# A change to a kernel

A Trainium2 kernel in raw Bass. Each change is traced through the code before it is run; then its result is given, and at the end why.

## The inputs

The reference program's inputs, by name, type and shape:

~~~text
x: float32 [3125, 256]
src: int32 [50000]
dst: int32 [50000]
edge_attr_16: float32 [50000, 16]
edge_type_3: int32 [50000]
node_type_6: int32 [3125]
L0_gnn_Wk: float32 [6, 256, 256]
L0_gnn_bk: float32 [6, 256]
L0_gnn_Wq: float32 [6, 256, 256]
L0_gnn_bq: float32 [6, 256]
L0_gnn_Wv: float32 [6, 256, 256]
L0_gnn_bv: float32 [6, 256]
L0_gnn_relation_pri: float32 [3, 8]
L0_gnn_Wa: float32 [3, 32, 32]
L0_gnn_Wm: float32 [3, 32, 32]
L0_gnn_ln_g: float32 [256]
L0_gnn_ln_b: float32 [256]
L0_mix_Wqkv: float32 [768, 256]
L0_mix_ln1_g: float32 [256]
L0_mix_ln1_b: float32 [256]
L0_mix_W1: float32 [256, 256]
L0_mix_b1: float32 [256]
L0_mix_W2: float32 [256, 256]
L0_mix_b2: float32 [256]
L0_mix_ln2_g: float32 [256]
L0_mix_ln2_b: float32 [256]
L0_ffn_attention_mask: float32 [8, 1, 1, 128]
L0_ffn_wr: float32 [256, 1]
L0_ffn_br: float32 [1]
L0_ffn_w1: float32 [256, 1024]
L0_ffn_b1: float32 [1024]
L0_ffn_w2: float32 [1024, 256]
L0_ffn_b2: float32 [256]
~~~

## The kernel

This version passes the check below. Parts that the changes do not touch are left out, as marked.

~~~python
from contextlib import ExitStack
import numpy as np
import concourse.bass as bass
import concourse.mybir as mybir
F32 = mybir.dt.float32
I32 = mybir.dt.int32
BF16 = mybir.dt.bfloat16
ALU = mybir.AluOpType
ACT = mybir.ActivationFunctionType
AX = mybir.AxisListType.X
RMAX = bass.bass_isa.ReduceOp.max
ds = bass.ds
P = 128
N, D = 3125, 256
C = D // P
H, DK = 8, 32
NTY, ETY = 6, 3
TH = ETY * H
NT = -(-N // P)
NP = NT * P
LAST = N - (NT - 1) * P
NS = (N + NTY * (P - 1)) // P
E = 50000
EG = 4
BT = 2 * EG
NB = -(-E // (P * BT))
ET = NB * BT
NG = ET // EG
NHG = 2 * NG
RING = 6
QRING = 4
WN = 21
KW = WN * ETY
NPASS = -(-N // (2 * WN))
ERAW = -(-ET // P)
UN, CG = 6, 3
NU = -(-NG // UN)
NCK = -(-NG // CG)
RW = 2 * WN
CR = CG * RW
HW = NHG // 2
# ... lines 42 to 48 stand in the diff
EPS_LN, EPS_ATTN = 1e-5, 1e-6
# ... lines 50 to 56 stand in the diff
    def scratch(name, shape, dt=F32):
        return nc.dram_tensor(name, shape, dt, kind="Internal").ap()
    kv_d = scratch("kv_scratch", (NP + NS * P, 2 * D))
    q_d = scratch("q_scratch", (NP + NS * P, ETY * D))
    xn_d = scratch("xn_scratch", (NP, D))
    mix_d = scratch("mix_scratch", (NP, D))
    agg_d = scratch("agg_scratch", (AR, D))
    v_d = scratch("edge_v_scratch", (NB, P, BT * D))
    x_d = a["x"]
    q_rows = q_d.rearrange("n (t d) -> (n t) d", d=D)
    with ExitStack() as ctx:
        def sb(name, shape, dt=F32):
            return ctx.enter_context(nc.sbuf_tensor(name, shape, dt))
        class Arena:
            def __init__(self, name, size):
                self.t, self.size, self.at = sb(name, [P, size]), size, 0
            def reset(self, at=0):
                self.at = at
            def take(self, *shape):
                n = int(np.prod(shape))
                v = self.t[:, self.at:self.at + n]
                self.at += n
                assert self.at <= self.size, self.at
                if len(shape) == 2:
                    return v.rearrange("p (a b) -> p a b", b=shape[1])
                if len(shape) == 3:
                    return v.rearrange("p (a b c) -> p a b c", b=shape[1], c=shape[2])
                if len(shape) == 4:
                    return v.rearrange("p (a b c d) -> p a b c d", b=shape[1], c=shape[2], d=shape[3])
                return v
        ident = sb("ident", [P, P])
        identb = sb("identb", [P, P], BF16)
        ones = sb("ones", [P, P])
        wqT = sb("wqT", [P, C, D])
        w1T = sb("w1T", [P, C, D])
        w2T = sb("w2T", [P, C, D])
        vec_names = ["L0_gnn_ln_g", "L0_gnn_ln_b", "L0_mix_ln2_g", "L0_mix_ln2_b", "L0_mix_b2", "L0_ffn_b2",
                     "L0_mix_ln1_g", "L0_mix_ln1_b"]
        vecs = {n: sb("v_" + n, [P, D]) for n in vec_names}
        wr = sb("wr", [P, D])
# ... lines 97 to 116 left out
        w_all = sb("w_all", [P, NT])
# ... lines 118 to 123 left out
        rows = rows_1[:, :, 0:D]
# ... lines 125 to 272 left out
        ga, xn = big.take(GR, D), big.take(GR, D)
        gb = big.take(3, D)
        x3 = big.take(XR, D)
        xo2 = big.take(D)
        fh = big.take(2, FJ, GT * P)
        sm3, mv3, rs3 = big.take(3, 6), big.take(3, 2), big.take(3, 2)
        sm4, mv4, rs4 = big.take(3, 6), big.take(3, 2), big.take(3, 2)
# ... lines 280 to 340 left out
        def at_least(eng, event, count):
            if count > 0:
                eng.wait_ge(event, count)
# ... lines 344 to 351 left out
        def type_marks(c, dve, in_t, tmp):
            for t in range(ETY):
                c(dve.scalar_tensor_tensor(tmp, typf[:, :], float(t), in_t, ALU.is_equal, ALU.mult))
                c(dve.tensor_scalar(mask3[:, :, t], tmp, 1.0, -BIG, ALU.subtract, ALU.mult))
# ... lines 356 to 371 left out
        xn_done, T_ps, cols_done, k_ps, min_done, exp_done, kf_done, acc_done = (
            sem(n) for n in ("xn", "xT_ps", "cols", "k_ps", "kmin", "kexp", "kf", "acc"))
# ... lines 374 to 388 left out
        with nc.Block() as block:
            @block.sync
            def _(sp):
# ... lines 392 to 397 left out
                for j in range(5):
                    n = 5 if j < 4 else 4
                    sp.dma_start(rows[:, 5 * j:5 * j + n, :],
# ... lines 401 to 403 left out
                sp.dma_start(rows[0:LAST, NT - 1, :], x_d[(NT - 1) * P:N, :]).then_inc(s_x, 16)
# ... lines 405 to 426 left out
                for name in mix_vecs:
                    sp.dma_start(vecs[name][:, :], a[name].rearrange("(r d) -> r d", r=1).to_broadcast([P, D])
# ... lines 429 to 441 left out
                for t in range(ETY):
                    sp.dma_start(q_d[N:NP, t * D:(t + 1) * D], rows[LAST:P, NT - 1, :]).then_inc(s_padst, 16)
# ... lines 444 to 449 left out
                def keep_mix(t):
# ... lines 451 to 453 left out
                    if t.t == 2:
                        for name in late_vecs:
                            sp.dma_start(vecs[name][:, :], a[name].rearrange("(r d) -> r d", r=1).to_broadcast([P, D])
                                         ).then_inc(s_late, 16)
                        sp.dma_start(wr[:, :], a["L0_ffn_wr"].rearrange("(r d) o -> r (d o)", r=1).to_broadcast([P, D])
# ... lines 459 to 469 left out
            def _(pool):
# ... lines 471 to 474 left out
                pool.memset(rows[:, NT - 1, :], 0.0).then_inc(s_clear, 1)
# ... lines 476 to 558 left out
                def gained(t):
                    if t is None:
                        return
                    if t.t == 0:
                        pool.wait_ge(s_pri, 1)
                    seen(pool, m_xh, t)
                    seen(pool, m_c, t.at(-3))
                    pool.tensor_tensor(x1g[:, t.t % 3, :], xh[:, t.k, :], vecs["L0_mix_ln1_g"][:, :], ALU.mult).then_inc(m_xg, 1)
# ... lines 567 to 570 left out
                for s in range(NS + 1):
                    t, m = Tile(s // 2, s % 2, NS), Tile(s // 2, s % 2, NT)
                    roots(m.at(-5), m_c, m_r2, 1)
                    gained(m.at(-2))
# ... lines 575 to 582 left out
            def _(act):
                def normalise(t):
# ... lines 585 to 588 left out
                    act.activation(rows[:, t, :], rows[:, t, :], ACT.Identity, bias=nmr_all[:, t:t + 1],
                                   scale=rstd_all[:, t:t + 1]).then_inc(xn_done, 1)
                def store_rows(t):
                    if t >= 0 and t % 5 == 4:
                        act.wait_ge(xn_done, t + 1)
                        act.dma_start(xn_d[(t - 4) * P:(t + 1) * P, :].rearrange("(t p) d -> p t d", p=P),
                                      rows[:, t - 4:t + 1, :]).then_inc(s_xnst, 16)
# ... lines 596 to 601 left out
                for t in range(NT):
                    front(t + 1)
                    act.wait_ge(k_ps, t + 1)
                    at_least(act, exp_done, t - 1)
                    act.activation(kmin[:, t % 2, :], ps[2 + t % 2][:, 0:D], ACT.Relu, scale=-1.0).then_inc(min_done, 1)
                    at_least(act, kf_done, t - 1)
# ... lines 608 to 694 left out
            def _(pe):
# ... lines 696 to 702 left out
                def front(t):
# ... lines 704 to 706 left out
                    at_least(pe, cols_done, t - 1)
                    for ch in range(C):
                        ins = pe.transpose(ps[t % 2][:, ch * P:(ch + 1) * P], rows[:, t, ch * P:(ch + 1) * P], ident[:, :])
# ... lines 710 to 719 left out
                def turn_edges(j, turn):
                    pe.wait_ge(s_rawf, 1)
                    at_least(pe, s_edge, turn)
# ... lines 723 to 728 left out
                for t in range(NT):
# ... lines 730 to 732 left out
                    at_least(pe, kf_done, t - 1)
# ... lines 734 to 878 left out
            def _(dve):
# ... lines 880 to 890 left out
                v3 = "p (y t) -> p y t"
                dve.tensor_copy(before_ty, ps[7][:, 0:NTY * NT].rearrange(v3, y=NTY))
                dve.tensor_copy(total_ty, ps[7][:, 256:256 + NTY * NT].rearrange(v3, y=NTY))
                c(dve.tensor_copy(scan[0], ps[7][:, 256:256 + NTY * NT].rearrange(v3, y=NTY)))
                def statistics(part):
                    first, end = PARTS[part], PARTS[part + 1]
                    for t in range(first, end):
# ... lines 898 to 901 left out
                        ins = dve.bn_stats(stats[:, t, :], rows[:, t, :])
                    c(ins)
                    for t in range(first, end):
                        ins = dve.bn_aggr(mv_all[:, t, :], stats[:, t, :])
                    ins.then_inc(s_var, 1)
                def front(part):
                    dve.wait_ge(s_rstd, part + 1)
                    for t in range(PARTS[part], PARTS[part + 1]):
                        dve.tensor_scalar(rows[:, t, :], rows[:, t, :], mv_all[:, t, 0:1], rstd_all[:, t:t + 1],
                                          ALU.subtract, ALU.mult).then_inc(xn_done, 1)
                statistics(0)
                step, at = 1, 0
                while step < NT:
                    dve.tensor_copy(scan[1 - at][:, :, 0:step], scan[at][:, :, 0:step])
                    c(dve.tensor_tensor(scan[1 - at][:, :, step:NT], scan[at][:, :, step:NT], scan[at][:, :, 0:NT - step],
                                        ALU.add))
                    step, at = 2 * step, 1 - at
# ... lines 919 to 926 left out
                def positions():
                    c(dve.tensor_tensor(before_ty, before_ty, scan[at], ALU.add))
                    c(dve.tensor_tensor(before_ty, before_ty, total_ty, ALU.subtract))
# ... lines 930 to 960 left out
                def distances():
                    c(dve.tensor_tensor(halves(rel), halves(dstf[:, :]),
                                        base0.rearrange("p (g k) -> p g k", k=1).to_broadcast([P, NHG, 2]), ALU.subtract))
                    c(dve.memset(next0, -BIG))
                    c(dve.tensor_tensor(next0[:, 0:NHG - 1], base0[:, 1:NHG], base0[:, 0:NHG - 1], ALU.subtract))
# ... lines 966 to 969 left out
                def outside():
                    c(dve.tensor_tensor(rel, valid[:, :], inw, ALU.subtract))
# ... lines 972 to 985 left out
                def scaled_blocks():
                    dve.wait_ge(s_bias, 16 * N_BIAS)
                    dve.wait_ge(s_bd, 16 * (P // DK) * 2)
                    c(dve.tensor_tensor(vecs["L0_mix_ln2_b"][:, :], vecs["L0_mix_ln2_b"][:, :], vecs["L0_gnn_ln_b"][:, :],
                                        ALU.add))
                    c(dve.tensor_tensor(vecs["L0_mix_b2"][:, :], vecs["L0_mix_b2"][:, :], vecs["L0_mix_ln1_b"][:, :], ALU.add))
# ... lines 992 to 1001 left out
                for t in range(NT):
                    at_least(dve, acc_done, t - 1)
# ... lines 1004 to 1089 left out
                def attend(t):
# ... lines 1091 to 1102 left out
                    cm(dve.tensor_tensor(tx[:, t.k, :], tx[:, t.k, :], rows[:, t.t, :], ALU.add))
                    cm(dve.bn_stats(sts[:, t.k, :], tx[:, t.k, :]))
                    dve.bn_aggr(mvs[:, t.k, :], sts[:, t.k, :]).then_inc(m_tx, 1)
                def residual(t):
# ... lines 1107 to 1112 left out
                    cm(dve.tensor_tensor(x2m[:, t.k, :], x2m[:, t.k, :], vecs["L0_mix_b2"][:, :], ALU.add))
                    cm(dve.bn_stats(sts[:, 2 + t.k, :], x2m[:, t.k, :]))
                    dve.bn_aggr(mvs[:, 2 + t.k, :], sts[:, 2 + t.k, :]).then_inc(m_c, 1)
                def finish(t):
# ... lines 1117 to 1119 left out
                    cm(dve.scalar_tensor_tensor(x2m[:, t.k, :], x2m[:, t.k, :], mvs[:, 2 + t.k, 0:1], vecs["L0_mix_ln2_g"][:, :],
                                                ALU.subtract, ALU.mult))
                    seen(dve, m_xin, t, 16)
                    cm(dve.tensor_tensor(xr[:, t.k, :], xr[:, t.k, :], vecs["L0_mix_ln2_b"][:, :], ALU.add))
# ... lines 1124 to 1168 left out
            def _(sp):
                def q_window(g):
                    s, u = g % QRING, g // QRING
                    at_least(sp, qd, g - QRING + 1)
# ... lines 1173 to 1192 left out
            def _(pool):
                def rows_of(g):
                    s = g % RING
                    at_least(pool, yd, g - RING + 1)
# ... lines 1197 to 1238 left out
            def _(act):
                def distances(g):
# ... lines 1241 to 1244 left out
                    at_least(act, qd, g - 1)
                    act.wait_ge(ab, g + 1)
                    act.activation(ohT[:, g % 2, :], dist, ACT.Relu, bias=ones[:, 0:1], scale=-1.0).then_inc(oh, 1)
                def onehots(g):
# ... lines 1249 to 1253 left out
                    at_least(act, oc, g)
# ... lines 1255 to 1259 left out
                    at_least(act, yd, g - RING + 1)
# ... lines 1261 to 1263 left out
                def exponentials(b):
# ... lines 1265 to 1267 left out
                    at_least(act, zz, b - 1)
                    at_least(act, ws, b - 1)
# ... lines 1270 to 1309 left out
            def _(pe):
                def spread_keys(g):
                    if not in_range(g):
                        return
                    at_least(pe, oh, g)
# ... lines 1315 to 1320 left out
                def target_rows(g):
# ... lines 1322 to 1326 left out
                    at_least(pe, pr, g - 1)
# ... lines 1328 to 1333 left out
                def window_sums(g):
# ... lines 1335 to 1338 left out
                    at_least(pe, ue, g)
# ... lines 1340 to 1360 left out
                def turn_maxima(b):
# ... lines 1362 to 1364 left out
                    at_least(pe, mr, b)
                    pe.transpose(ps[1][:, 0:P], mx[:, b % 2, :], ident[:, :]).then_inc(mT, 1)
                def spread_maxima(b):
# ... lines 1368 to 1370 left out
                    at_least(pe, sbt, b)
# ... lines 1372 to 1409 left out
            def _(dve):
# ... lines 1411 to 1429 left out
                def mark(b):
# ... lines 1431 to 1433 left out
                    at_least(dve, exd, b - 1)
# ... lines 1435 to 1438 left out
                def maxima(b):
# ... lines 1440 to 1442 left out
                    at_least(dve, mT, b - 1)
# ... lines 1444 to 1450 left out
                def subtract(b):
# ... lines 1452 to 1455 left out
                    dve.tensor_tensor(v, v, mB_ps.rearrange("p (k j) -> p k j", k=1).to_broadcast([P, BT, TH]), ALU.subtract
# ... lines 1457 to 1481 left out
                for b in range(NB + 2):
# ... lines 1483 to 1487 left out
                    subtract(b - 1)
# ... lines 1489 to 1496 left out
                with dve.If(n > 1):
# ... lines 1498 to 1522 left out
                    dve.tensor_tensor(fb_s3, fb_s3, mB_ps.rearrange("p (e j) -> p e j", e=1).to_broadcast([P, ET, TH]),
                                      ALU.subtract).then_inc(fb_f1, 1)
# ... lines 1525 to 1539 left out
                    with dve.Fori(0, NPASS) as r:
                        for hg in range(2):
                            cw.turn(2 * r + hg, 9)
                            cw(dve.tensor_scalar(fb_f, dstf[:, :], fb_off, None, ALU.subtract))
# ... lines 1544 to 1567 left out
                            settle(dve)
        new_stage()
        vc, pc = sem("vector_step"), sem("pool_step")
        s_mneg, s_fexp, s_fz, s_fac, s_fsp, s_fspc = (sem(n) for n in (
            "maxima_negated", "factors_exp", "totals_ps", "factors", "factors_ps", "factors_ready"))
        s_index, s_base, s_baseT, s_same, s_tail, s_nodes, s_zrow, s_zst = (sem(n) for n in (
            "index_constants", "bases_float", "bases_turned", "bases_compared", "tail_rows", "node_rows", "zero_row",
            "zero_row_stored"))
        sc_first, sc_second, ck_ps, ck_kept = (sem(n) for n in (
            "scaled_first", "scaled_second", "rows_ps", "rows_kept"))
        ck_st, mix_in = pair("rows_stored"), sem("mix_in")
        s_fw, s_head, s_tails = sem("ffn_weights_in"), pair("heads_in"), pair("tails_in")
        s_total, s_totalk, s_totalst = pair("totals_ps"), pair("totals_kept"), sem("totals_stored")
        ga_in, xn_in = ([sem(f"{n}{k}") for k in range(GR)] for n in ("agg_in", "xn_in"))
        ad, st3, v3, r3, g1, gs, st4, v4, r4, x3d, rwd, gt = (sem(n) for n in (
            "with_xn", "gnn_stats", "gnn_var", "gnn_rstd", "gained", "summed", "ffn_stats", "ffn_var", "ffn_rstd",
            "xf", "row", "gate"))
        x3_T, x3_Tc, h_ps, hd, y_in, y_ok, out_ok, out_st = (sem(n) for n in (
            "xf_turned", "xf_copied", "h_ps", "h", "y_ps", "y", "out", "out_stored"))
        s_const3, s_cnt, s_tot, s_eq, s_eqsum, vsel = (sem(n) for n in (
            "select_constants", "counted", "counts_summed", "equals_marked", "equals_summed", "select_step"))
        rows, cols = rows_c, cols_c
        def unit_groups(k):
            return min(UN, NG - k * UN)
        def chunk_groups(ck):
            return min(CG, NG - ck * CG)
        def chunks_through(k):
            return min(NCK, (k + 1) * (UN // CG))
        def scale(eng, k, ch):
            n, g0 = unit_groups(k), k * UN
            return eng.tensor_tensor(stg[k % 2][:, ch, :, 0:n * RW].rearrange("p t (g m) -> p t g m", g=n),
                                     ustore[:, g0:g0 + n, ch, :].rearrange("p g (m t) -> p t g m", t=ETY),
                                     fsp[:, ch, :, g0:g0 + n].rearrange("p t (g m) -> p t g m", m=1)
                                     .to_broadcast([P, ETY, n, RW]), ALU.mult)
        def period(p):
            return range(GT * p, min(NT, GT * p + GT))
        def slot_of(p, s):
            return p * (NQ + GT) + s - (GT if p else 0)
# ... lines 1606 to 1617 stand in the diff
                sp.dma_start(rows[:, :, :], mix_d.rearrange("(t p) d -> p t d", p=P)).then_inc(mix_in, 16)
                def load_heads(part):
                    sp.dma_start(heads[0:HW, part, :],
                                 agg_d[1 + part * HW * WN:1 + (part + 1) * HW * WN, :].rearrange("(p s) d -> p s d", s=WN)[:, 0, :]
                                 ).then_inc(s_head[part], 16)
                sp.dma_start(fw1, a["L0_ffn_w1"].rearrange("(c p) f -> p c f", p=P)).then_inc(s_fw, 16)
                sp.dma_start(fw2, a["L0_ffn_w2"].rearrange("(j p) d -> p j d", p=P)).then_inc(s_fw, 16)
                sp.wait_ge(s_zrow, 1)
                sp.dma_start(agg_d[0:1, :], zrow[0:1, :]).then_inc(s_zst, 16)
                for k in range(NU):
                    sp.wait_ge(ck_kept, chunks_through(k))
                    ck0 = k * (UN // CG)
                    full = sum(1 for ck in range(ck0, chunks_through(k)) if chunk_groups(ck) == CG)
                    if full:
                        sp.dma_start(agg_d[1 + ck0 * CR:1 + (ck0 + full) * CR, :].rearrange("(c p) d -> p c d", p=CR),
                                     keep[0:CR, k % 2, 0:full, :]).then_inc(ck_st[k % 2], 16)
                    else:
                        n = chunk_groups(ck0) * RW
                        sp.dma_start(agg_d[1 + ck0 * CR:1 + ck0 * CR + n, :], keep[0:n, k % 2, 0, :]).then_inc(ck_st[k % 2], 16)
                    if k == HALF_AT + 2:
                        for i in range(2):
                            sp.wait_ge(ck_st[i], 16 * ((HALF_AT + 2 - i) // 2))
                        load_heads(0)
                for i in range(2):
                    sp.wait_ge(ck_st[i], 16 * ((NU + 1 - i) // 2))
                load_heads(1)
                def load_xn(t):
                    at_least(sp, ad, t - GR + 1)
                    sp.dma_start(xn[:, t % GR, :], xn_d[t * P:(t + 1) * P, :]).then_inc(xn_in[t % GR], 16)
                sp.wait_ge(sc_first, NU)
                sp.wait_ge(sc_second, NU)
                for t in range(GR):
                    load_xn(t)
                for m in range(2):
                    sp.wait_ge(s_totalk[m], 1)
                    sp.dma_start(agg_d[T_AT + m * HW:T_AT + (m + 1) * HW, :], total[0:HW, m, :]).then_inc(s_totalst, 16)
                sp.wait_ge(s_totalst, 32)
                for t in range(GR, NT):
                    load_xn(t)
                for t in range(NT):
                    n = P if t < NT - 1 else LAST
                    sp.wait_ge(out_ok, t + 1)
                    sp.dma_start(out[t * P:t * P + n, :], rows[0:n, t, :]).then_inc(out_st, 16)
                sp.wait_ge(out_st, 16 * NT)
            @block.gpsimd
            def _(pool):
# ... lines 1664 to 1666 left out
                pool.tensor_copy(tail_f, tail_i)
                pool.tensor_copy(node_f, node_i3).then_inc(s_index, 1)
                pool.wait_ge(s_tail, 1)
                pool.wait_ge(s_zst, 16)
                for i in range(2):
                    pool.wait_ge(ck_st[i], 16 * ((HALF_AT + 2 - i) // 2))
                def load_tails(part):
                    pool.indirect_dma_start(tails[0:HW, part, :], None, agg_d[0:1 + (T_AT - 1 if part else (HALF_AT + 1) * UN * RW), :],
                                            bass.IndirectOffsetOnAxis(ap=tail_i[0:HW, part:part + 1], axis=0)
                                            ).then_inc(s_tails[part], 16)
                load_tails(0)
                pool.wait_ge(sc_first, NU)
                pool.wait_ge(sc_second, NU)
                pool.iota(digits_i, pattern=[[1, 15]], base=1, channel_multiplier=0)
                pool.memset(flip_i, -1)
                pool.memset(top_i, -2 ** 31)
                c(pool.memset(limit, -BIG))
                c(pool.memset(tri3, 1.0))
                c(pool.affine_select(out=tri3, in_=tri3, compare_op=ALU.is_ge, fill=0.0, base=-1,
                                     pattern=[[1, P]], channel_multiplier=-1))
                pool.affine_select(out=limit, in_=limit, compare_op=ALU.is_ge, fill=BIG, base=LAST - 1,
                                   pattern=[[0, 1]], channel_multiplier=-1).then_inc(s_const3, 1)
                for i in range(2):
                    pool.wait_ge(ck_st[i], 16 * ((NU + 1 - i) // 2))
                load_tails(1)
                def gather(t):
                    if t >= NT:
                        return
                    at_least(pool, g1, t - GR + 1)
                    pool.indirect_dma_start(ga[:, t % GR, :], None, agg_d[0:AR, :],
                                            bass.IndirectOffsetOnAxis(ap=node_i3[:, t:t + 1], axis=0)
                                            ).then_inc(ga_in[t % GR], 16)
                def root(t, ready, mv, rs, done):
                    if not 0 <= t < NT:
                        return
                    pool.wait_ge(ready, t + 1)
                    pool.tensor_scalar(rs[:, t % 3, 1:2], mv[:, t % 3, 1:2], EPS_LN, None, ALU.add).then_inc(done, 1)
                    pool.wait_ge(done, 2 * t + 1)
# ... lines 1705 to 1716 stand in the diff
                act.activation(fexp[0:TH, :], mall[0:TH, :], ACT.Exp, bias=mneg[0:TH, :]).then_inc(s_fexp, 1)
                act.wait_ge(s_fsp, 1)
                for ch in range(C):
                    ins = act.activation(fsp[:, ch, :, :].rearrange("p t g -> p (t g)"), ps[1 + ch][:, 0:ETY * NG], ACT.Copy)
                ins.then_inc(s_fspc, 1)
                for ck in range(NCK):
                    k, n = ck // (UN // CG), chunk_groups(ck) * RW
                    act.wait_ge(ck_ps, ck + 1)
                    at_least(act, ck_st[k % 2], 16 * (k // 2))
                    act.activation(keep[0:n, k % 2, ck % (UN // CG), :], ps[4 + ck % 4][0:n, 0:D], ACT.Copy).then_inc(ck_kept, 1)
                act.wait_ge(s_total[0], 1)
                act.activation(total[0:HW, 0, :], ps[0][0:HW, 0:D], ACT.Copy).then_inc(s_totalk[0], 1)
                def put(t):
                    act.wait_ge(x3_T, t + 1)
                    act.activation(cols[:, :, t * P:(t + 1) * P], chunks(ps[6 + t % 2][:, 0:D]), ACT.Copy).then_inc(x3_Tc, 1)
                def puts(first, last):
                    for t in range(first, last):
                        put(t)
                    return max(first, last)
                def gelu(p, q):
                    w = len(period(p)) * P
                    at_least(act, y_in, min(NT, GT * (p - 1)))
                    act.wait_ge(h_ps, p * NQ + q + 1)
                    for j in range(FS):
                        f = q * FS + j
                        ins = act.activation(fh[:, p % 2, f, 0:w], hslot[q % 2][:, j * GT * P:j * GT * P + w],
                                             ACT.Gelu_apprx_tanh, bias=fb1[:, f:f + 1])
                    ins.then_inc(hd, 1)
                n = puts(0, GT)
                for p in range(NPER + 1):
                    if p < NPER:
                        for q in range(NQ):
                            gelu(p, q)
                            n = puts(n, turned(p, q))
                    if p > 0:
                        for t in period(p - 1):
                            n = puts(n, turned(p, NQ + t % GT))
            @block.tensor
            def _(pe):
# ... lines 1756 to 1768 left out
                for ck in range(NCK):
                    k, n, at = ck // (UN // CG), chunk_groups(ck) * RW, ck % (UN // CG) * CR
                    at_least(pe, ck_kept, ck - 3)
# ... lines 1772 to 1788 left out
                def turn(t):
                    pe.wait_ge(x3d, t + 1)
                    at_least(pe, x3_Tc, t - 1)
                    for ch in range(C):
                        ins = pe.transpose(ps[6 + t % 2][:, ch * P:(ch + 1) * P], x3[:, t % XR, ch * P:(ch + 1) * P], ident[:, :])
                    ins.then_inc(x3_T, 1)
# ... lines 1795 to 1798 left out
                def up(p, q):
                    w = len(period(p)) * P
                    pe.wait_ge(x3_Tc, min(NT, GT * (p + 1)))
                    at_least(pe, hd, p * NQ + q - 1)
                    for j in range(FS):
                        f = q * FS + j
                        for ch in range(C):
                            ins = pe.matmul(hslot[q % 2][:, j * GT * P:j * GT * P + w], fw1[:, ch, f * P:(f + 1) * P],
                                            cols[:, ch, GT * p * P:GT * p * P + w], start=(ch == 0), stop=(ch == C - 1))
                    ins.then_inc(h_ps, 1)
                def down(t):
                    p = t // GT
                    pe.wait_ge(hd, (p + 1) * NQ)
                    at_least(pe, y_ok, t - 1)
                    for f in range(FJ):
                        ins = pe.matmul(ps[4 + t % 2][:, 0:D], fh[:, p % 2, f, t % GT * P:(t % GT + 1) * P], fw2[:, f, :],
                                        start=(f == 0), stop=(f == FJ - 1))
                    ins.then_inc(y_in, 1)
                def count(slot):
                    r = slot - COUNT_AT
# ... lines 1819 to 1827 left out
                n = turns(0, GT)
                for p in range(NPER + 1):
                    if p < NPER:
                        for q in range(NQ):
                            up(p, q)
                            n = turns(n, turned(p, q))
                            count(slot_of(p, q))
                    if p > 0:
                        for t in period(p - 1):
                            down(t)
                            n = turns(n, turned(p, NQ + t % GT))
                            count(y_slot(t))
            @block.vector
            def _(dve):
# ... lines 1842 to 1856 left out
                def shared_nodes():
# ... lines 1858 to 1866 left out
                    c(dve.tensor_tensor(slot_p[0:HW, :], base_p[0:HW, 1, :], base_p[0:HW, 0, :], ALU.subtract))
# ... lines 1868 to 1872 left out
                    c(dve.tensor_tensor(step_f[:, 1:NHG], base_f[:, 1:NHG], base_f[:, 0:NHG - 1], ALU.subtract))
                    c(dve.tensor_scalar(step_f, step_f, 4096.0, None, ALU.add))
                def last_base(t):
                    c(dve.scalar_tensor_tensor(junk, base_f[:, 0:NHG], node_f[:, t:t + 1], step_f, ALU.is_le, ALU.mult,
                                               accum_out=last_f[:, t:t + 1]))
                def node_rows():
                    c(dve.tensor_copy(last_i, last_f))
                    c(dve.tensor_scalar(cnt_i, last_i, 12, None, ALU.arith_shift_right))
                    c(dve.tensor_scalar(last_i, last_i, 4095, None, ALU.bitwise_and))
                    c(dve.tensor_copy(cnt_f, cnt_i))
                    c(dve.tensor_copy(last_f, last_i))
                    c(dve.tensor_tensor(last_f, node_f, last_f, ALU.subtract))
                    c(dve.tensor_scalar(is_head, last_f, 0.0, None, ALU.is_equal))
                    c(dve.tensor_scalar(no_row, cnt_f, 0.0, None, ALU.is_equal))
                    c(dve.scalar_tensor_tensor(no_row, last_f, float(WN), no_row, ALU.is_ge, ALU.max))
                    c(dve.scalar_tensor_tensor(last_f, cnt_f, float(WN), last_f, ALU.mult, ALU.add))
                    c(dve.scalar_tensor_tensor(cnt_f, cnt_f, float(T_AT + WN - 2), last_f, ALU.add, ALU.subtract))
                    c(dve.tensor_tensor(cnt_f, cnt_f, is_head, ALU.mult))
                    c(dve.tensor_tensor(last_f, last_f, cnt_f, ALU.add))
                    c(dve.tensor_scalar(cnt_f, last_f, -1.0, float(WN - 1), ALU.mult, ALU.add))
                    c(dve.tensor_tensor(cnt_f, cnt_f, no_row, ALU.mult))
                    c(dve.tensor_tensor(last_f, last_f, cnt_f, ALU.add))
                    dve.tensor_scalar(node_i3, last_f, float(1 - WN), None, ALU.add).then_inc(s_nodes, 1)
                dve.wait_ge(s_fspc, 1)
                at = 0
                for k in range(NU):
                    at_least(dve, ck_ps, chunks_through(k - 2) if k > 1 else 0)
                    scale(dve, k, 0).then_inc(sc_first, 1)
                    scale(dve, k, 1).then_inc(sc_second, 1)
                    if k == 1:
                        shared_nodes()
                    elif k > 1:
                        for t in range(at, min(NT, at + 2)):
                            last_base(t)
                        at = min(NT, at + 2)
                assert at == NT
                node_rows()
                dve.wait_ge(s_total[1], 1)
                dve.tensor_copy(total[0:HW, 1, :], ps[1][0:HW, 0:D]).then_inc(s_totalk[1], 1)
                def keep_y(t):
# ... lines 1913 to 1970 stand in the diff
                cs(dve.tensor_scalar(w_all[:, :], w_all[:, :], br[:, :], None, ALU.add))
                cs(dve.tensor_tensor(w_all[:, NT - 1:NT], w_all[:, NT - 1:NT], limit, ALU.min))
                def digit(r):
                    shift = 32 - BITS * (r + 1)
                    if r == 0:
                        def as_float(v, key, n):
                            cs(dve.tensor_scalar(v, key, 31, None, ALU.arith_shift_right))
                            cs(dve.tensor_tensor(v, v, flip_i.to_broadcast([P, n]), ALU.bitwise_xor))
                            cs(dve.tensor_tensor(v, v, top_i.to_broadcast([P, n]), ALU.bitwise_or))
                            cs(dve.tensor_tensor(v, v, key, ALU.bitwise_xor))
                        cs(dve.tensor_scalar(cand_i, digits_i, shift, None, ALU.logical_shift_left))
                        as_float(bits_i, cand_i, 15)
                    else:
                        cs(dve.scalar_tensor_tensor(bits_i, digits_i, shift, theta_i.to_broadcast([P, 15]),
                                                    ALU.logical_shift_left, ALU.bitwise_xor))
                    cs(dve.tensor_tensor(reach, w_all[:, :].rearrange("p (a t) -> p a t", a=1).to_broadcast([P, 15, NT]),
                                         bits_i.bitcast(F32).rearrange("p (a t) -> p a t", t=1).to_broadcast([P, 15, NT]),
                                         ALU.is_ge))
                    dve.tensor_reduce(counts, reach, AX, ALU.add).then_inc(s_cnt, 1)
                    dve.wait_ge(s_tot, r + 1)
                    cs(dve.scalar_tensor_tensor(enough, ps[7][:, 0:15], float(KSEL), ones[:, 0:15], ALU.is_ge, ALU.mult,
                                                accum_out=room))
                    cs(dve.tensor_copy(digit_i, room))
                    if r == 0:
                        cs(dve.tensor_scalar(digit_i, digit_i, shift, None, ALU.logical_shift_left))
                        as_float(theta_i, digit_i, 1)
                    else:
                        cs(dve.scalar_tensor_tensor(theta_i, digit_i, shift, theta_i, ALU.logical_shift_left,
                                                    ALU.bitwise_xor))
                for r in range(ROUNDS):
                    while n < NT and y_slot(n) < COUNT_AT + r:
                        keep_y(n)
                        n += 1
                    digit(r)
                theta = theta_i.bitcast(F32)
                dve.tensor_scalar(marks[:, 1, :], w_all[:, :], theta, None, ALU.is_gt)
                dve.tensor_scalar(marks[:, 0, :], w_all[:, :], theta, None, ALU.is_equal).then_inc(s_eq, 1)
                while n < NT and y_slot(n) < COUNT_AT + ROUNDS:
                    keep_y(n)
                    n += 1
                dve.wait_ge(s_eqsum, 1)
                cs(dve.tensor_reduce(room, ps[7][:, NT:2 * NT], AX, ALU.add))
                cs(dve.tensor_scalar(room, room, -1.0, float(KSEL), ALU.mult, ALU.add))
                cs(dve.tensor_copy(run[0], ps[7][:, 0:NT]))
                cs(dve.tensor_tensor(ahead, ps[7][:, 64:64 + NT], run[0], ALU.subtract))
                step, at = 1, 0
                while step < NT:
                    dve.tensor_copy(run[1 - at][:, 0:step], run[at][:, 0:step])
                    cs(dve.tensor_tensor(run[1 - at][:, step:NT], run[at][:, step:NT], run[at][:, 0:NT - step], ALU.add))
                    step, at = 2 * step, 1 - at
                cs(dve.tensor_tensor(ahead, ahead, run[at], ALU.add))
                cs(dve.scalar_tensor_tensor(ahead, ahead, room, marks[:, 0, :], ALU.is_lt, ALU.mult))
                cs(dve.tensor_tensor(ahead, ahead, marks[:, 1, :], ALU.add))
                cs(dve.tensor_tensor(sel[:, :], ahead, w_all[:, :], ALU.mult))
                def output(t):
                    dve.wait_ge(y_ok, t + 1)
                    row = rows[:, t, :].rearrange("p (c n) -> p c n", c=C)
                    dve.scalar_tensor_tensor(row, cols[:, :, t * P:(t + 1) * P], sel[:, t:t + 1], row, ALU.mult, ALU.add
                                             ).then_inc(out_ok, 1)
# ... lines 2030 to 2041 stand in the diff
        "L0_ffn_w1", "L0_ffn_w2", "L0_ffn_b2"]
def kernel(**inputs):
    import concourse.bacc as _bacc
    from concourse.bass_utils import run_bass_kernel_spmd as _run
    nc = _bacc.Bacc("TRN2", target_bir_lowering=False, num_devices=1)
    lay = {name: np.ascontiguousarray(inputs[name]) for name in _INS}
    lay["mix_WqkvT"] = np.ascontiguousarray(np.asarray(inputs["L0_mix_Wqkv"]).T)
    lay["mix_W1T"] = np.ascontiguousarray(np.asarray(inputs["L0_mix_W1"]).T)
    lay["mix_W2T"] = np.ascontiguousarray(np.asarray(inputs["L0_mix_W2"]).T)
    lay["mix_b1_cols"] = np.ascontiguousarray(np.asarray(inputs["L0_mix_b1"]).reshape(-1, P).T)
    lay["ffn_b1_cols"] = np.ascontiguousarray(np.asarray(inputs["L0_ffn_b1"]).reshape(-1, P).T)
    for name in ("ln1_g", "ln1_b"):
        lay["mix_" + name + "_cols"] = np.ascontiguousarray(np.asarray(inputs["L0_mix_" + name]).reshape(-1, P).T)
    lay["gnn_bq_cols"] = np.ascontiguousarray(np.asarray(inputs["L0_gnn_bq"]).reshape(NTY, C, P).transpose(2, 0, 1))
    lay["gnn_WaT"] = np.ascontiguousarray(np.asarray(inputs["L0_gnn_Wa"]).transpose(0, 2, 1))
    arrays, args = {}, {}
    for name, v in lay.items():
        arrays[f"in_{name}"] = v
        args[name] = nc.dram_tensor(f"in_{name}", v.shape, mybir.dt.from_np(v.dtype), kind="ExternalInput").ap()
    out = nc.dram_tensor("out_0", (N, D), F32, kind="ExternalOutput").ap()
    build(nc, args, out)
    r = _run(nc, [arrays], core_ids=[0])
    return r.results[0]["out_0"]
~~~

## The check

Each version is built for the chip and then run in the instruction-level simulator with its race detector on. The run must end, and the outputs must be finite and agree with the reference within bounds. A version can fail by a data race, a semaphore race, a deadlock, NaN or inf, wrong values, a read of memory that it has not written, or a refusal by the build. The simulator fills memory that was never written with NaN and refuses most reads of bytes that still belong to an earlier tile.

## Change 1, to the kernel above

~~~diff
--- before.py
+++ after.py
@@ -42,7 +42,7 @@
 HALF_AT = 8
 T_AT = 1 + NG * RW
 AR = T_AT + NHG
-GR, XR, LEAD = 8, 6, 6
+GR, XR = 8, 6
 F = 4 * D
 FJ = F // P
 KSEL = max(1, int(0.5 * N)) - 1
@@ -50,7 +50,8 @@
 BIG = -3.0e38
 EMPTY = -1.0e30
 BITS, ROUNDS = 4, 8
-GT, NQ, COUNT_AT = 2, 2, 34
+GT, NQ, COUNT_AT = 2, 2, 28
+TURNS = 7, 8
 FS = FJ // NQ
 NPER = -(-NT // GT)
 def build(nc, a, out):
@@ -1606,12 +1607,12 @@
         def y_slot(t):
             return slot_of(t // GT + 1, NQ + t % GT)
         def turned(p, s):
-            n = GT + 3 * (slot_of(p, s) + 1) // 4
+            n = GT + TURNS[0] * (slot_of(p, s) + 1) // TURNS[1]
             if s >= (NQ + GT - 2 if p else NQ - 1):
                 n = max(n, GT * (p + 2))
             return min(NT, n)
-        def y_step(t):
-            return GT + 2 - (-3 * (y_slot(t) + 1) // 4)
+        def normed_before(t):
+            return min(NT, GT + 1 - (-TURNS[0] * (y_slot(t) + 1) // TURNS[1]))
         with nc.Block() as block:
             @block.sync
             def _(sp):
@@ -1705,12 +1706,17 @@
                     pool.tensor_tensor(rs[:, t % 3, 0:1], rs[:, t % 3, 1:2], nhalf[:, 0:1], ALU.pow).then_inc(done, 1)
                 pool.wait_ge(s_nodes, 1)
                 pool.wait_ge(s_totalst, 32)
-                for t in range(LEAD):
+                for t in range(3):
                     gather(t)
-                for t in range(NT + 1):
+                for t in range(0, NT, 2):
                     root(t, v3, mv3, rs3, r3)
-                    root(t - 1, v4, mv4, rs4, r4)
-                    gather(t + LEAD)
+                    if t == 0:
+                        gather(3)
+                    root(t + 1, v3, mv3, rs3, r3)
+                    root(t, v4, mv4, rs4, r4)
+                    root(t + 1, v4, mv4, rs4, r4)
+                    gather(t + 4)
+                    gather(t + 5)
             @block.scalar
             def _(act):
                 act.wait_ge(s_mneg, 1)
@@ -1913,58 +1919,85 @@
                     dve.wait_ge(y_in, t + 1)
                     dve.tensor_tensor(cols[:, :, t * P:(t + 1) * P], chunks(ps[4 + t % 2][:, 0:D]),
                                       chunks(vecs["L0_ffn_b2"][:, :]), ALU.add).then_inc(y_ok, 1)
-                def layer_norms(i):
-                    new, mid, old = i < NT, 0 <= i - 1 < NT, i >= 2
-                    m, o = i - 1, i - 2
-                    if new:
-                        k = i % GR
-                        dve.wait_ge(ga_in[k], 16 * (i // GR + 1))
-                        dve.wait_ge(xn_in[k], 16 * (i // GR + 1))
-                        dve.tensor_tensor(ga[:, k, :], ga[:, k, :], xn[:, k, :], ALU.add).then_inc(ad, 1)
-                    if mid:
-                        dve.wait_ge(r3, 2 * m + 2)
-                        at_least(dve, rwd, m - 2)
-                        dve.scalar_tensor_tensor(gb[:, m % 3, :], ga[:, m % GR, :], mv3[:, m % 3, 0:1], vecs["L0_gnn_ln_g"][:, :],
-                                                 ALU.subtract, ALU.mult).then_inc(g1, 1)
-                    if new:
-                        dve.wait_ge(ad, i + 1)
-                        dve.bn_stats(sm3[:, i % 3, :], ga[:, k, :]).then_inc(st3, 1)
-                    if old:
-                        dve.wait_ge(r4, 2 * o + 2)
-                        at_least(dve, x3_T, o - XR + 1)
-                        at_least(dve, gt, o - XR + 1)
-                        dve.tensor_scalar(x3[:, o % XR, :], gb[:, o % 3, :], mv4[:, o % 3, 0:1], rs4[:, o % 3, 0:1], ALU.subtract,
-                                          ALU.mult).then_inc(x3d, 1)
-                    if mid:
-                        dve.wait_ge(g1, m + 1)
-                        dve.scalar_tensor_tensor(gb[:, m % 3, :], gb[:, m % 3, :], rs3[:, m % 3, 0:1], rows[:, m, :], ALU.mult,
-                                                 ALU.add).then_inc(gs, 1)
-                    if old:
-                        dve.wait_ge(x3d, o + 1)
-                        dve.wait_ge(gs, o + 1)
-                        dve.tensor_tensor(rows[:, o, :], gb[:, o % 3, :], x3[:, o % XR, :], ALU.add).then_inc(rwd, 1)
-                    if new:
-                        dve.wait_ge(st3, i + 1)
-                        at_least(dve, r3, 2 * (i - 2))
-                        dve.bn_aggr(mv3[:, i % 3, :], sm3[:, i % 3, :]).then_inc(v3, 1)
-                    if mid:
-                        dve.wait_ge(gs, m + 1)
-                        dve.bn_stats(sm4[:, m % 3, :], gb[:, m % 3, :]).then_inc(st4, 1)
-                    if old:
-                        at_least(dve, gt, o)
-                        dve.tensor_tensor_reduce(xo2, x3[:, o % XR, :], wr[:, :], 1.0, 0.0, ALU.mult, ALU.add,
-                                                 w_all[:, o:o + 1]).then_inc(gt, 1)
-                    if mid:
-                        dve.wait_ge(st4, m + 1)
-                        at_least(dve, r4, 2 * (m - 2))
-                        dve.bn_aggr(mv4[:, m % 3, :], sm4[:, m % 3, :]).then_inc(v4, 1)
+                def with_mix_input(i):
+                    k = i % GR
+                    dve.wait_ge(ga_in[k], 16 * (i // GR + 1))
+                    dve.wait_ge(xn_in[k], 16 * (i // GR + 1))
+                    dve.tensor_tensor(ga[:, k, :], ga[:, k, :], xn[:, k, :], ALU.add).then_inc(ad, 1)
+                def gnn_stats(i):
+                    dve.wait_ge(ad, i + 1)
+                    dve.bn_stats(sm3[:, i % 3, :], ga[:, i % GR, :]).then_inc(st3, 1)
+                def gnn_var(i):
+                    dve.wait_ge(st3, i + 1)
+                    at_least(dve, r3, 2 * (i - 2))
+                    dve.bn_aggr(mv3[:, i % 3, :], sm3[:, i % 3, :]).then_inc(v3, 1)
+                def gained(i):
+                    dve.wait_ge(v3, i + 1)
+                    at_least(dve, rwd, i - 2)
+                    dve.scalar_tensor_tensor(gb[:, i % 3, :], ga[:, i % GR, :], mv3[:, i % 3, 0:1], vecs["L0_gnn_ln_g"][:, :],
+                                             ALU.subtract, ALU.mult).then_inc(g1, 1)
+                def with_rows(i):
+                    dve.wait_ge(r3, 2 * i + 2)
+                    dve.wait_ge(g1, i + 1)
+                    dve.scalar_tensor_tensor(gb[:, i % 3, :], gb[:, i % 3, :], rs3[:, i % 3, 0:1], rows[:, i, :], ALU.mult,
+                                             ALU.add).then_inc(gs, 1)
+                def ffn_stats(i):
+                    dve.wait_ge(gs, i + 1)
+                    dve.bn_stats(sm4[:, i % 3, :], gb[:, i % 3, :]).then_inc(st4, 1)
+                def ffn_var(i):
+                    dve.wait_ge(st4, i + 1)
+                    at_least(dve, r4, 2 * (i - 2))
+                    dve.bn_aggr(mv4[:, i % 3, :], sm4[:, i % 3, :]).then_inc(v4, 1)
+                def normed(i):
+                    dve.wait_ge(r4, 2 * i + 2)
+                    dve.wait_ge(v4, i + 1)
+                    at_least(dve, x3_T, i - XR + 1)
+                    at_least(dve, gt, i - XR + 1)
+                    dve.tensor_scalar(x3[:, i % XR, :], gb[:, i % 3, :], mv4[:, i % 3, 0:1], rs4[:, i % 3, 0:1], ALU.subtract,
+                                      ALU.mult).then_inc(x3d, 1)
+                def row_so_far(i):
+                    dve.wait_ge(x3d, i + 1)
+                    dve.tensor_tensor(rows[:, i, :], gb[:, i % 3, :], x3[:, i % XR, :], ALU.add).then_inc(rwd, 1)
+                def gate(i):
+                    at_least(dve, gt, i)
+                    dve.tensor_tensor_reduce(xo2, x3[:, i % XR, :], wr[:, :], 1.0, 0.0, ALU.mult, ALU.add,
+                                             w_all[:, i:i + 1]).then_inc(gt, 1)
+                def normalise_pair(a):
+                    b = a + 1 if a + 1 < NT else None
+                    for step in (with_mix_input, gnn_stats, gnn_var):
+                        step(a)
+                    if b:
+                        for step in (with_mix_input, gnn_stats, gnn_var):
+                            step(b)
+                    gained(a)
+                    if a > 0:
+                        row_so_far(a - 2)
+                        gate(a - 2)
+                    if b:
+                        gained(b)
+                    with_rows(a)
+                    ffn_stats(a)
+                    if b:
+                        with_rows(b)
+                    ffn_var(a)
+                    if b:
+                        ffn_stats(b)
+                        ffn_var(b)
+                    if a > 0:
+                        row_so_far(a - 1)
+                        gate(a - 1)
+                    normed(a)
+                    if b:
+                        normed(b)
                 dve.wait_ge(mix_in, 16)
                 n = 0
-                for i in range(NT + 2):
-                    layer_norms(i)
-                    while n < NT and y_step(n) <= i:
+                for i in range(0, NT, 2):
+                    normalise_pair(i)
+                    while n < NT and normed_before(n) <= i + 2:
                         keep_y(n)
                         n += 1
+                row_so_far(NT - 1)
+                gate(NT - 1)
                 cs = Chain(dve, vsel)
                 dve.wait_ge(s_const3, 1)
                 dve.wait_ge(gt, NT)
@@ -2030,12 +2063,12 @@
                 dve.wait_ge(rwd, NT)
                 m = 0
                 while m < NT:
+                    for t in range(m, min(m + 5, n)):
+                        output(t)
+                    m = min(m + 5, n)
                     if n < NT:
                         keep_y(n)
                         n += 1
-                    for t in range(m, min(m + 3, n)):
-                        output(t)
-                    m = min(m + 3, n)
 _INS = ["x", "src", "dst", "edge_type_3", "node_type_6", "L0_gnn_Wk", "L0_gnn_Wq", "L0_gnn_bk",
         "L0_gnn_bv", "L0_gnn_Wv", "L0_gnn_relation_pri", "L0_gnn_Wm", "L0_gnn_ln_g", "L0_gnn_ln_b",
         "L0_mix_b2", "L0_mix_ln1_g", "L0_mix_ln1_b", "L0_mix_ln2_g", "L0_mix_ln2_b", "L0_ffn_wr", "L0_ffn_br",
~~~

### Trace

1. Hunks in order.
   - Constants: `LEAD` removed, `COUNT_AT` 34→28, `TURNS = 7, 8` added.
   - `turned`: rate 3/4→7/8. It paces PE turns and ACT puts (`ps[6]`, `ps[7]`, `cols`).
   - `y_step` becomes `normed_before`, capped by `min(NT, ...)`. It paces `keep_y` on DVE.
   - Pool: three gathers first, then roots in pairs, with `gather(t+4)` and `gather(t+5)` (`ga`, `rs3`, `rs4`, `r3`, `r4`).
   - DVE: `layer_norms` becomes `normalise_pair` (`ga`, `gb`, `x3`, `mv3`, `mv4`, `rows`, `w_all`), with a tail `row_so_far(24)`, `gate(24)`.
   - Output loop: outputs before `keep_y`, batches of 5.

2. Numbers. NT = 25, GT = 2, NQ = 2, NPER = 13. `slot_of(p, s)` is 4p+s-2 for p>0, and s for p=0. `y_slot(t)` is 4(t//2+1)+t%2: t=0→4, t=1→5, t=2→8, t=11→25, t=12→28, t=13→29, t=24→52.

3. `turned`. Slot 0 gives 2+7//8 = 2. Slot 1 gives max(3, 4) = 4. Slot 3 gives 5, slot 4 gives 6, slot 19 gives 2+140//8 = 19, slot 25 gives 2+182//8 = 24, slot 26 gives 25. All turns are thus issued by slot 26. `up(p, q)` needs 2(p+1) tiles copied, and the override `n = max(n, GT * (p + 2))` supplies them.

4. Pool against DVE. Does the first pair get its data? `gather(0..2)` come first; DVE does `with_mix_input(0)` through `gnn_var(0)`, Pool does `root(0, v3...)`, then `gather(3)`, then `root(1, v3...)`. DVE has issued `gnn_var(1)` before its first wait on r3. In `with_rows(0)` it waits `r3 >= 2`, and in `with_rows(1)` `r3 >= 4`. Pool then waits v4 for 0 and 1, issued by `ffn_var(0)` and `ffn_var(1)` without needing r4. `normed(0)` waits `r4 >= 2`, and Pool supplies it. `gather(4)` and `gather(5)` follow; pair 2 needs tiles 2 and 3, which are already gathered. No cycle. `gather(t+5)` for t=8 is gather(13), which waits `g1 >= 6`; pair 4 satisfied that.

5. `gb` has three slots. `gained(a)` waits `rwd >= a-2`; the previous pair ended with `row_so_far(a-3)`, so rwd is a-2. `gained(b)` waits `rwd >= a-1`, given by `row_so_far(a-2)` just above it. `row_so_far(a-1)` follows later in the pair. For a=24, b is None, and `row_so_far(23)` still runs in the pair, with 24 in the tail. The last Pool trip calls `root(25)`, which returns on `if not 0 <= t < NT`. These orders close.

6. Does the `x3` ring stall? `normed(24)` waits `x3_T >= 19`, so `turn(18)` at slot 19. Before it stands `down(7)` (slot 17), which waits `y_ok >= 6`, so `keep_y(5)`. `normed_before(5)` is 3+ceil(98/8) = 16, so it was issued after pair 14. Closed.

7. Early `keep_y`. `normed_before(0)` = 3+ceil(35/8) = 8, so `keep_y(0)` is issued after pair 6, with x3d = 8. `down(0)` at slot 4 is preceded by turns through tile 4 only. Enough. `normed_before(1)` = 9 lands after pair 8; its down needs 6 tiles. Enough.

8. A middle trip, i=14: i+2 = 16 admits n up to 5. At i=22, i+2 = 24: `normed_before(9)` with y_slot 21 is 3+ceil(154/8) = 23, admitted; n=10 (y_slot 24) is 3+ceil(175/8) = 25, not admitted. So n = 10 after pair 22.

9. The last trip, i=24: the test is `normed_before(n) <= i + 2`, so the bound is 26. `normed_before` never exceeds `min(NT, ...)` = 25. Does the while stop before n=25? n=10 gives 25, n=11 gives min(25, 26) = 25, n=12 gives 25, and n=24 gives 25 as well. All pass, so only `n < NT` ends the loop. DVE issues `keep_y(10)` through `keep_y(24)` before the tail and before any `digit(r)`. The old `y_step` had no cap: its largest bound, i=26, admitted 4+ceil(3(y+1)/4) <= 26, so y_slot <= 28, below its COUNT_AT of 34.

10. Can PE supply these? `keep_y(t)` has `dve.wait_ge(y_in, t + 1)`. `down(12)` at slot 28 is issued before its slot's count, so `keep_y(12)` can finish. `keep_y(13)` needs `y_in >= 14`, from `down(13)` at slot 29. In PE's stream the order is `down(12)`, turns, `count(28)`, then `down(13)`. With `COUNT_AT` = 28, `count(28)` has r = 0, the first counting matmul over `counts`.

11. What does `count` with r=0 wait for? Its body is left out. The printed other side is `dve.tensor_reduce(counts, reach, AX, ALU.add).then_inc(s_cnt, 1)` followed by `dve.wait_ge(s_tot, r + 1)`. The semaphore named "counted" has no reader among the printed lines, and the matmul must consume `counts`, so PE's wait for `s_cnt >= 1` belongs there. The first s_cnt increment is in `digit(0)`, after the pair loop in DVE's stream. DVE's stream stands at `keep_y(13)` in that loop. PE waits for s_cnt, DVE for y_in 14: a cycle on every schedule. ACT and Pool increment neither semaphore in the printed lines.

12. Would the later guard help? `while n < NT and y_slot(n) < COUNT_AT + r` restrains only keeps not yet issued; n would already be 25. It cannot undo step 9.

13. Count bank. Turns of odd tiles and the counts both use `ps[7]`. `put(23)` on ACT belongs to slot 25. At slot 28 PE has waited `hd >= 14` (gelu at slot 23) and, in `turn(24)`, `x3_Tc >= 23`, which covers only `put(22)`. Unless the hidden part of `count` waits on x3_Tc, the count could overlap ACT's read of `ps[7]`; the Trainium skill's PSUM page makes two engines on one bank and quadrant an error. The line is hidden, so this stays open. The count is never reached in any case.

14. Output loop. With n=25 it runs `output(0..4)` and on in fives; otherwise it starts with tiles already kept and makes progress by one keep per trip. `output` waits `y_ok`. Nothing wrong here, and it is not reached.

15. Weighing. The new pair order closes. The cap in `normed_before` against the bound i+2 = 26 releases every `keep_y` ahead of the digits, while PE must pass `count(28)` before `down(13)`. That stop is certain, and it precedes the possible `ps[7]` overlap. The forecast is a deadlock between DVE at `keep_y(13)` and PE at the first count.

Verdict before the run: it deadlocks (chance of passing: 5 in 100).

### Result

The version deadlocked.

~~~text
DeadlockException: Deadlock detected!
simulate(): machine quiescent with 21 timeline(s) still parked — deadlock:
  core 0 I-17473: parked on SemWait { wait: SyncWait { sync_type: semaphore, id: 168, ant_name: Some("s2_out"), wait_mode: sem_ge_imm, wait_value: Some(1), wait_reg: None }, receive_overhead_ns: 0 }
  core 0 I-18098: parked on SemWait { wait: SyncWait { sync_type: semaphore, id: 166, ant_name: Some("s2_y_ps"), wait_mode: sem_ge_imm, wait_value: Some(14), wait_reg: None }, receive_overhead_ns: 4 }
  core 0 I-18865: parked on SemWait { wait: SyncWait { sync_type: semaphore, id: 171, ant_name: Some("s2_counted"), wait_mode: sem_ge_imm, wait_value: Some(1), wait_reg: None }, receive_overhead_ns: 29 }
  core 0 I-19992: parked on SemWait { wait: SyncWait { sync_type: semaphore, id: 166, ant_name: Some("s2_y_ps"), wait_mode: sem_ge_imm, wait_value: Some(14), wait_reg: None }, receive_overhead_ns: 7 }
[cut]
~~~

## Trying a fix

Steps 9 to 11 hold: the parked `s2_y_ps` wait for 14 is `keep_y(13)`, `s2_counted` for 1 the first count; the message is cut. The pair loop needs the digits' `COUNT_AT` bound. Step 13's `ps[7]` overlap needs `x3_Tc` at `NT` before counting.

~~~diff
--- before.py
+++ after.py
@@ -1823,4 +1823,6 @@
                 def count(slot):
                     r = slot - COUNT_AT
+                    if r == 0:
+                        pe.wait_ge(x3_Tc, NT)
                     if 0 <= r < ROUNDS:
                         pe.wait_ge(x3_Tc, NT)
@@ -1994,5 +1996,5 @@
                 for i in range(0, NT, 2):
                     normalise_pair(i)
-                    while n < NT and normed_before(n) <= i + 2:
+                    while n < NT and normed_before(n) <= i + 2 and y_slot(n) < COUNT_AT:
                         keep_y(n)
                         n += 1
~~~

The pair loop now stops after `keep_y(11)`, whose `down(11)` stands at slot 25, so `digit(0)` can feed the count at slot 28. Later keeps follow the digit guards. The added wait needs `put(24)`, which ACT issues after `gelu(7, 0)`; that depends on `up(7, 0)` and `down(11)`, both before the count, so no cycle forms. Left-out count lines and the never-reached selection remain the risk. Chance of passing: 88 in 100.

The patched version passed the check.

The run confirms that bounding the early keeps by `COUNT_AT` ends the deadlock in the simulator; the patched version was not run on a chip. That bound cures the fault. Two parked waits stand at 14, one of them likely ACT's `gelu(8, 0)`. The added `x3_Tc` wait orders nothing new: the unchanged line `pe.wait_ge(x3_Tc, NT)` under `if 0 <= r < ROUNDS:` in the patch shows that `count` already had this wait. The try was therefore wrong that step 13's overlap called for a wait to be added; only the bound on the early keeps matters.

## Why change 1 failed

The deciding rule is in the code: each engine meets its waits in stream order, so a wait must not stand ahead of the work that its partner needs first.

Before the change, `y_step` had no cap and kept the early keeps below the old `COUNT_AT` of 34. A chip would hang as well (not run), since the debugging page of the Trainium skill names unsatisfiable semaphore waits as a cause of hangs.

The trace in hindsight. The forecast of a deadlock was right. Step 9 decided it, and step 10 placed `down(13)` behind `count(28)`. Step 11 inferred PE's wait on `s_cnt` from a left-out body; the message bears it out.

Step 13's "The count is never reached in any case" holds for the matmul only: PE does reach `count(28)` and is parked on its wait. The `ps[7]` overlap that steps 13 and 15 hold possible cannot occur. The line of `count` that the patch prints unchanged makes PE wait for all `NT` puts, `put(23)` among them, before it counts.

To carry over. When a pacing function that delays waits is capped, compare the cap with the largest loop bound it is tested against. If the bound reaches or exceeds the cap, every remaining wait is placed at that point of the stream at once, so check what the partner engine must first receive from later in that same stream.
